# A change to a kernel

A Trainium2 kernel in raw Bass. Each change is traced through the code before it is run; then its result is given, and at the end why.

## The inputs

The reference program's inputs, by name, type and shape:

~~~text
L0_attn_a_x: float32 [8, 512, 256]
L0_attn_a_Wq: float32 [256, 256]
L0_attn_a_Wk: float32 [256, 256]
L0_attn_a_Wv: float32 [256, 256]
L0_attn_a_Wo: float32 [256, 256]
L0_attn_a_Wbeta: float32 [16, 256]
L0_attn_a_rms_weight: float32 [256]
L0_attn_b_wq: float32 [256, 256]
L0_attn_b_bq: float32 [256]
L0_attn_b_wk: float32 [256, 256]
L0_attn_b_bk: float32 [256]
L0_attn_b_wv: float32 [256, 256]
L0_attn_b_bv: float32 [256]
L0_attn_b_wo: float32 [256, 256]
L0_attn_b_bo: float32 [256]
L0_ffn_W_exp: float32 [256, 1024]
L0_ffn_b_exp: float32 [1024]
L0_ffn_up_weights: float32 [10, 512, 2, 2]
L0_ffn_up_bias: float32 [1024]
L0_ffn_down_weights: float32 [10, 512, 2, 2]
L0_ffn_W_con: float32 [1024, 256]
L0_ffn_b_con: float32 [256]
L0_ffn_down_bias: float32 [256]
L1_attn_a_log_dt: float32 [256]
L1_attn_a_log_A_real: float32 [256, 32]
L1_attn_a_A_imag: float32 [256, 32]
L1_attn_a_C_real: float32 [256, 32]
L1_attn_a_C_imag: float32 [256, 32]
L1_attn_a_W: float32 [256, 256]
L1_attn_a_b: float32 [256]
L1_attn_b_W_in: float32 [256, 1288]
L1_attn_b_conv_w: float32 [768, 4]
L1_attn_b_conv_b: float32 [768]
L1_attn_b_dt_bias: float32 [8]
L1_attn_b_A_log: float32 [8]
L1_attn_b_norm_w: float32 [512]
L1_attn_b_W_out: float32 [512, 256]
L1_ffn_weight: float32 [256, 256]
L1_ffn_gate_w: float32 [8, 256]
L1_ffn_lora_U: float32 [8, 16, 256]
L1_ffn_lora_V: float32 [8, 256, 16]
~~~

## The kernel

This version passes the check below. Parts that the changes do not touch are left out, as marked.

~~~python
from contextlib import ExitStack
import concourse.bass as bass
from concourse import mybir
ALU = mybir.AluOpType
ACT = mybir.ActivationFunctionType
F32 = mybir.dt.float32
F32R = mybir.dt.float32r
AX = mybir.AxisListType
P = 128
B, S, D = 8, 512, 256
TPB = S // P
NT = B * TPB
# ... lines 13 to 41 left out
    def sem(self, name, ctx=None):
        handle = self.nc.alloc_semaphore(name)
        self.sems.append(handle)
        return handle
# ... lines 46 to 50 left out
def spread(ap, shape, axis):
    return ap.unsqueeze(axis).broadcast_to(shape)
# ... lines 53 to 201 left out
class FeedForward:
# ... lines 203 to 219 left out
        sem = lambda n: core.sem(f"{tag}_{n}")
# ... lines 221 to 313 left out
    def vector(self, dve, between, after_rows=lambda b, j: None):
        nc, core, bf, psT, psY, NH = self.nc, self.core, self.bf, self.psT, self.psY, self.NH
        tt = nc.vector.tensor_tensor
        def split_up(k):
            nc.vector.tensor_copy(self.up_hi[:, k, :], bf.up[:, k, :]).then_inc(self.up_hi_done, 1)
            dve.wait_ge(self.up_hi_done, k + 1)
            tt(self.up_lo[:, k, :], bf.up[:, k, :], self.up_hi[:, k, :], ALU.subtract).then_inc(self.up_done, 1)
        def split_down(n):
# ... lines 322 to 324 left out
            tt(self.down[:, half, 1, :], bf.down[:, half, :], self.down[:, half, 0, :],
               ALU.subtract).then_inc(self.down_done, 1)
        def rest_of_turned(b):
            for k in range(KD):
                dve.wait_ge(self.x_hi_done, KD * b + k + 1)
                tt(self.x_lo[:, k, :], psT[k], self.x_hi[:, k, :], ALU.subtract).then_inc(self.x_lo_done, 1)
        def parts_of_hidden(b, m):
# ... lines 332 to 336 left out
            tt(self.h_lo[:, m, :], self.h[:, n % self.RING, :], self.h_hi[:, m, :],
               ALU.subtract).then_inc(self.h_lo_done, 1)
# ... lines 339 to 408 left out
def mixture_stage(nc, core, mx, tag, beside=None, out=None):
    with ExitStack() as ctx:
# ... lines 411 to 422 left out
        sem = lambda n: core.sem(f"{tag}_{n}", ctx)
# ... lines 424 to 532 left out
        def _(dve):
# ... lines 534 to 549 left out
            for b in range(B):
# ... lines 551 to 555 left out
                nc.vector.tensor_tensor(gate[:], pair[:, :, :, ER:], spread(gmax[:], [P, 2, 2, G], 3),
                                        ALU.subtract).then_inc(shifted, 1)
# ... lines 558 to 564 left out
                nc.vector.scalar_tensor_tensor(gate4, gate4, 1.0 / R_LORA, spread(gsum[:], [P, TPB, G], 2),
# ... lines 566 to 569 left out
                for h in range(2):
                    nc.vector.tensor_tensor(
                        tg[:, 2 * h:2 * h + 2, :].rearrange("p t (e r) -> p t e r", e=G),
                        pair[:, h, :, 0:ER].rearrange("p t (e r) -> p t e r", e=G),
                        spread(gate[:, h], [P, 2, G, R_LORA], 3), ALU.mult).then_inc(tg_done, 1)
# ... lines 575 to 610 left out
class ConvTaps:
# ... lines 612 to 707 left out
    def vector(self, nc, dve, b, j):
# ... lines 709 to 711 left out
        tt, ts, stt = nc.vector.tensor_tensor, nc.vector.tensor_scalar, nc.vector.scalar_tensor_tensor
        f3 = [f[:, q, :].rearrange("p (t i) -> p t i", i=NI) for q in range(4)]
        over_i = lambda t: spread(t, [P, NMT, NI], 2)
        ix = spread(idx[:, NJ:], [P, NMT, NI], 1)
        HALF = NMT // 2
        half = lambda u: slice(u * HALF, (u + 1) * HALF)
        over_j = lambda t, u: spread(t[:, half(u)], [P, HALF, NJ], 2)
        jx = spread(idx[:, 0:NJ], [P, HALF, NJ], 1)
# ... lines 720 to 723 left out
        def cmul(o_re, o_im, a_re, a_im, b_re, b_im, s0, s1):
            step(tt(s0, a_re, b_re, ALU.mult))
            step(tt(s1, a_im, b_im, ALU.mult))
            step(tt(o_re, s0, s1, ALU.subtract))
# ... lines 728 to 730 left out
        at = (b, j)
        if at == (0, 3):
# ... lines 733 to 735 left out
            step(stt(DR, AR, -1.0, DT, ALU.mult, ALU.mult))
# ... lines 737 to 739 left out
            step(tt(FR, TURN, RN, ALU.subtract))
# ... lines 741 to 750 left out
        if at == (1, 4):
            step(tt(f[:, 0, :], f[:, 0, :], f[:, 2, :], ALU.subtract))
# ... lines 753 to 757 left out
        if b == 2 and j > 2:
            step(tt(g_im[:, half(j - 3)], g_im[:, half(j - 3)], g_re[:, half(j - 3)], ALU.subtract))
# ... lines 760 to 776 left out
        if at == (3, 4):
            cmul(T0, T1, NRE, NIM, AR, ABS, RN, FR)
            step(stt(NRE, T0, 2.0, DEN, ALU.mult, ALU.mult))
            step(stt(NIM, T1, 2.0, DEN, ALU.mult, ALU.mult))
# ... lines 781 to 784 left out
        if at == (4, 2):
            step(tt(self.f_re[:], f3[0], f3[1], ALU.subtract))
# ... lines 787 to 790 left out
        if at == (5, 0):
            step(stt(self.f_im[:], f3[0], -1.0, f3[1], ALU.mult, ALU.subtract))
# ... lines 793 to 841 left out
def conv_stage(nc, core, lc, tag):
    with ExitStack() as ctx:
# ... lines 844 to 852 left out
        sem = lambda n: core.sem(f"{tag}_{n}", ctx)
        xn_done, f_ps, prod_done, part_done, y_done, c_ps, g_done, o_ps, xb_done, x_done, bn_done = (
            sem("xn_done"), sem("f_ps"), sem("prod_done"), sem("part_done"), sem("y_done"), sem("c_ps"),
            sem("g_done"), sem("o_ps"), sem("xb_done"), sem("x_done"), sem("bn_done"))
# ... lines 857 to 860 left out
        def _(act):
# ... lines 862 to 871 left out
            for i in range(PAIRS):
                if i + 1 < PAIRS:
                    normalize(i + 1)
                for u in range(2 * KD):
# ... lines 876 to 879 left out
                    nc.scalar.activation(g[:, i % 2, b, k, :], psY[:, u % 2, :], ACT.Gelu).then_inc(g_done, 1)
        @block.tensor
        def _(pe):
# ... lines 883 to 893 left out
            def inverse(i, u):
# ... lines 895 to 898 left out
                pe.wait_ge(g_done, max(4 * i + u - 1, 0))
# ... lines 900 to 905 left out
            def project(i, b):
                pe.wait_ge(g_done, 4 * i + KD * (b + 1))
# ... lines 908 to 1004 left out
def distance_attention_stage(nc, core, bf, tag, wq, wk, bq, bk, wv, bv, wo, bo, sel):
    with ExitStack() as ctx:
# ... lines 1007 to 1033 left out
        on = sbf("on", [P, TPB, D])
# ... lines 1035 to 1049 left out
        sem = lambda n: core.sem(f"{tag}_{n}", ctx)
# ... lines 1051 to 1090 left out
        def at(b, per, c):
            r, k = b
            return k * per + c if r is None else r * (2 * per) + (k * per + c)
# ... lines 1094 to 1457 left out
        def _(pool):
# ... lines 1459 to 1468 left out
            def finish_split(b, own, p):
# ... lines 1470 to 1478 left out
                nc.gpsimd.tensor_tensor(parts[:, p % 2, 2, :], rest[:], parts[:, p % 2, 1, :],
                                        ALU.subtract).then_inc(split_done, 1)
# ... lines 1481 to 1510 left out
        def _(dve):
# ... lines 1512 to 1532 left out
            def take_projection(b, own, p):
# ... lines 1534 to 1544 left out
                tt(rest[:], raw[:], parts[:, p % 2, 0, :], ALU.subtract).then_inc(rest_done, 1)
            def first_length(b, own):
# ... lines 1547 to 1551 left out
                tt(r, ps, lens[:, 0, :], ALU.subtract).then_inc(ring_out, 1)
            def other_lengths(b, own):
# ... lines 1554 to 1557 left out
                tt(lens[:, 2, :], r, lens[:, 1, :], ALU.subtract).then_inc(len_done, 1)
# ... lines 1559 to 1567 left out
            def norm_rows(b, own, j):
# ... lines 1569 to 1574 left out
                tt(on[:, j, :].rearrange("p (h d) -> p h d", h=NH), heads_ps[:, :, 0:HD],
                   spread(rec[:], [P, NH, HD], 2), ALU.mult).then_inc(ring_out, 1)
# ... lines 1577 to 1683 left out
DI = 512
HM, PM = 8, 64
# ... lines 1686 to 1689 left out
class StateSpaceWeights:
    def __init__(self, core, w_in, conv_w, conv_b, dt_bias, a_log, norm_w, w_out, upto):
        sb = core.sbuf
        WIN = 2 * DI + 2 * NST + HM
        self.win = sb("sw_win", [P, KD, WIN])
        self.win_hi, self.win_lo = core.halves("sw_win_hi", [P, KD, WIN]), core.halves("sw_win_lo", [P, KD, WIN])
        self.wdt = core.halves("sw_wdt", [P, KD, 2, HM])
        self.wout = sb("sw_wout", [P, KI, D])
        self.cw = sb("sw_cw", [P, NCT, TAPS])
        self.cb = sb("sw_cb", [P, NCT])
        self.nw = sb("sw_nw", [P, KI])
        self.dtb = sb("sw_dtb", [P, HM])
        self.neg_a = sb("sw_neg_a", [P, HM])
        self.tri = sb("sw_tri", [P, P])
        self.loaded = core.sem("sw_loaded")
        self.win_hi_done, self.win_done = core.sem("sw_win_hi_done"), core.sem("sw_win_done")
        self.wdt_hi_done, self.wdt_done = core.sem("sw_wdt_hi_done"), core.sem("sw_wdt_done")
        self.sources = (w_in, conv_w, conv_b, dt_bias, a_log, norm_w, w_out, upto)
    def load(self, sp):
        w_in, conv_w, conv_b, dt_bias, a_log, norm_w, w_out, upto = self.sources
        for dst, src in ((self.win[:], w_in.rearrange("(k p) n -> p k n", p=P)),
                         (self.wout[:], w_out.rearrange("(k p) n -> p k n", p=P)),
                         (self.cw[:], conv_w), (self.cb[:], conv_b), (self.nw[:], norm_w),
                         (self.dtb[:], dt_bias.unsqueeze(0).broadcast_to([P, HM])),
                         (self.neg_a[:], a_log.unsqueeze(0).broadcast_to([P, HM])), (self.tri[:], upto)):
            sp.dma_start(dst, src).then_inc(self.loaded, 16)
    def scalar(self, nc, act, b):
        k = b - 2
        if k in range(KD):
            act.wait_ge(self.loaded, 128)
            nc.scalar.activation(self.win_hi[:, k, :], self.win[:, k, :], ACT.Identity).then_inc(self.win_hi_done, 1)
    def vector(self, nc, dve, b):
        k = b - 3
        if k in range(KD):
            dve.wait_ge(self.win_hi_done, k + 1)
            nc.vector.tensor_tensor(self.win_lo[:, k, :], self.win[:, k, :], self.win_hi[:, k, :],
                                    ALU.subtract).then_inc(self.win_done, 1)
        if b == B - 3:
            steps = self.win[:, :, 2 * DI + 2 * NST:]
            nc.vector.tensor_copy(self.wdt[:, :, 0, :], steps).then_inc(self.wdt_hi_done, 1)
            dve.wait_ge(self.wdt_hi_done, 1)
            nc.vector.tensor_tensor(self.wdt[:, :, 1, :], steps, self.wdt[:, :, 0, :],
                                    ALU.subtract).then_inc(self.wdt_done, 1)
def state_space_stage(nc, core, tag, sw):
    with ExitStack() as ctx:
        WIN = 2 * DI + 2 * NST + HM
        sbf = lambda n, s: core.sbuf(f"{tag}_{n}", s, ctx)
        win_hi, win_lo, wout, cw, cb, nw, dtb, neg_a, tri = (
            sw.win_hi, sw.win_lo, sw.wout, sw.cw, sw.cb, sw.nw, sw.dtb, sw.neg_a, sw.tri)
        xn = sbf("xn", [P, TPB, D])
        x_hi = core.halves(f"{tag}_x_hi", [P, KD, S], ctx)
        x_lo = core.halves(f"{tag}_x_lo", [P, KD, S], ctx)
        padded = sbf("padded", [P, NCT, TAPS - 1 + S])
        xbc2 = sbf("xbc", [P, 2, NCT, S])
        z2 = sbf("z", [P, 2, TPB, DI])
        dv2 = sbf("dv", [P, 2, 11, TPB, HM])
        xdt = sbf("xdt", [P, 2, DI])
        xdec = sbf("xdec", [P, 2, DI])
        b_tok = sbf("b_tok", [P, 2, NST])
        gm = sbf("gm", [P, 2, P])
        lt = sbf("lt", [P, 2, HM, P])
        st = sbf("st", [P, DI])
        st2 = sbf("st2", [P, DI])
        yo = sbf("yo", [P, DI])
        y = sbf("y", [P, TPB, DI])
        ybn = sbf("ybn", [P, TPB, 6])
        ymv = sbf("ymv", [P, TPB, 2])
        yr = sbf("yr", [P, TPB])
        yT = sbf("yT", [P, 2, KI, P])
        psP = core.psum(f"{tag}_psP", [P, 2, 512], ctx)
        psX = core.psum(f"{tag}_psX", [P, 512], ctx)
        psG = core.psum(f"{tag}_psG", [P, 512], ctx)
        psDT = psG[:, D:D + 2 * TPB * HM]
        psC = core.psum(f"{tag}_psC", [P, 2, 512], ctx)
        psY = core.psum(f"{tag}_psY", [P, 512], ctx)
        psO = core.psum(f"{tag}_psO", [P, 512], ctx)
        sem = lambda n: core.sem(f"{tag}_{n}", ctx)
        loaded, cleared, scaled = sw.loaded, sem("cleared"), sem("scaled")
        a_exp = sem("a_exp")
        xn_done, tr_done, x_hi_done, x_lo_done = sem("xn_done"), sem("tr_done"), sem("x_hi_done"), sem("x_lo_done")
        p_ps, p_done, tap, conv_done, silu_done = sem("p_ps"), sem("p_done"), sem("tap"), sem("conv_done"), sem("silu_done")
        dt_ps, dt_step, dt_act, cs_ps = sem("dt_ps"), sem("dt_step"), sem("dt_act"), sem("cs_ps")
        x_ps, g_ps, c_ps = sem("x_ps"), sem("g_ps"), sem("c_ps")
        xdt_done, xdec_done, g_done, l_done, lexp_done, m_done = (
# ... lines 1774 to 1779 stand in the diff
        block = ctx.enter_context(nc.Block())
        NP_ = NCT + TPB
        (XD, AB, RL, DT, A, CS, TOT, DIF, EOUT, DEC, ETOT) = range(11)
        def batches(front, back):
            front()
            for b in range(B):
                back(b, b % 2, min(2, B - 1 - b))
        @block.tensor
        def _(pe):
            def turn_rows(b, k):
                if b:
                    pe.wait_ge(p_done, b * NP_)
                if k == 0:
                    pe.wait_ge(xn_done, b * TPB + TPB)
                for j in range(TPB):
                    last = nc.tensor.transpose(psP[:, k, j * P:(j + 1) * P], xn[:, j, k * P:(k + 1) * P],
                                               core.ident[:])
                last.then_inc(tr_done, 1)
            def project(b, v, p):
                if p == 0:
                    pe.wait_ge(x_lo_done, b * KD + 1)
                    pe.wait_ge(x_hi_done, b * KD + KD)
                elif p >= 2:
                    pe.wait_ge(p_done, b * NP_ + (p - 1))
                out = psP[:, p % 2, :]
                if p < NCT:
                    cols = slice(DI + p * P, DI + (p + 1) * P)
                    for k in range(KD):
                        nc.tensor.matmul(out, win_hi[:, k, cols], x_hi[:, k, :], start=(k == 0), stop=False)
                        nc.tensor.matmul(out, win_lo[:, k, cols], x_hi[:, k, :], start=False, stop=False)
                    if p == 0:
                        pe.wait_ge(x_lo_done, b * KD + KD)
                    for k in range(KD):
                        last = nc.tensor.matmul(out, win_hi[:, k, cols], x_lo[:, k, :], start=False, stop=(k == KD - 1))
                else:
                    rows = slice((p - NCT) * P, (p - NCT + 1) * P)
                    for k in range(KD):
                        nc.tensor.matmul(out, x_hi[:, k, rows], win_hi[:, k, 0:DI], start=(k == 0), stop=False)
                        nc.tensor.matmul(out, x_hi[:, k, rows], win_lo[:, k, 0:DI], start=False, stop=False)
                        last = nc.tensor.matmul(out, x_lo[:, k, rows], win_hi[:, k, 0:DI], start=False, stop=(k == KD - 1))
                last.then_inc(p_ps, 1)
            def project_dt(b):
                for j in range(TPB):
                    rows = slice(j * P, (j + 1) * P)
                    both, first = psDT[:, j * 2 * HM:(j + 1) * 2 * HM], psDT[:, j * 2 * HM:j * 2 * HM + HM]
                    for k in range(KD):
                        nc.tensor.matmul(both, x_hi[:, k, rows], sw.wdt[:, k].rearrange("p u h -> p (u h)"),
                                         start=(k == 0), stop=(k == KD - 1), skip_group_check=True)
                    for k in range(KD):
                        last = nc.tensor.matmul(first, x_lo[:, k, rows], sw.wdt[:, k, 0, :], start=False,
                                                stop=(k == KD - 1), skip_group_check=True)
                last.then_inc(dt_ps, 1)
            def sum_dt(b, v):
                steps = dv2[:, v, A].rearrange("p c h -> p (c h)")
                pe.wait_ge(dt_step, b * 8 + 5)
                nc.tensor.matmul(psO[:, 64:64 + TPB * HM], tri[:], steps, start=True, stop=True)
                nc.tensor.matmul(psO[:, 128:128 + TPB * HM], core.ones[:], steps,
                                 start=True, stop=True).then_inc(cs_ps, 1)
            def front():
                for k in range(KD):
                    turn_rows(0, k)
                pe.wait_ge(loaded, 128)
                pe.wait_ge(sw.win_done, KD)
                pe.wait_ge(sw.wdt_done, 1)
                for p in range(2):
                    project(0, 0, p)
                project_dt(0)
                for p in range(2, NCT):
                    project(0, 0, p)
                sum_dt(0, 0)
                for p in range(NCT, NP_):
                    project(0, 0, p)
            def back(b, u, more):
                at = lambda per, c: b * per + c
                xbc, dv = xbc2[:, u], dv2[:, u]
                if more:
                    for k in range(KD):
                        turn_rows(b + 1, k)
                pe.wait_ge(silu_done, at(NCT, NCT))
                pe.wait_ge(dt_step, at(8, 8))
                def chunk_inputs(c):
# ... lines 1861 to 1870 left out
                    if c:
                        pe.wait_ge(g_done, at(TPB, c))
# ... lines 1873 to 1883 left out
                    for h in range(HM):
# ... lines 1885 to 1888 left out
                for c in range(TPB):
# ... lines 1890 to 1911 left out
                    if more and c == 0:
                        pe.wait_ge(g_done, at(TPB, 2))
                        project_dt(b + 1)
                    pe.wait_ge(m_done, at(TPB, c + 1))
                    if b or c:
                        pe.wait_ge(y_done, at(TPB, c))
                    for h in range(HM):
                        last = nc.tensor.matmul(psY[:, h * PM:(h + 1) * PM], lt[:, c % 2, h, :],
                                                xdt[:, c % 2, h * PM:(h + 1) * PM], start=True, stop=True)
                    last.then_inc(yd_ps, 1)
                def turn_gated(j):
                    pe.wait_ge(yz_done, at(TPB, j + 1))
# ... lines 1924 to 1949 left out
        def _(act):
# ... lines 1951 to 1962 left out
            def take_projection(b, v, p):
# ... lines 1964 to 1969 left out
                else:
                    a(z2[:, v, p - NCT, :], psP[:, p % 2, :], ACT.Silu).then_inc(p_done, 1)
# ... lines 1972 to 1991 left out
                silu(0, 0, 0)
                silu(0, 0, 1)
                for p in range(NCT, NP_):
                    take_projection(0, 0, p)
                    silu(0, 0, 2 + p - NCT)
                normalise(1)
            def back(b, u, more):
                at = lambda per, c: b * per + c
                dv = dv2[:, u]
                if more:
                    take_rows(b + 1)
                act.wait_ge(dt_step, at(8, 8))
                for o, i in ((EOUT, CS), (DEC, DIF), (ETOT, TOT)):
                    a(dv[:, o], dv[:, i], ACT.Exp).then_inc(dt_act, 1)
                def decays(n):
                    act.wait_ge(c_ps, at(TPB, n + 1))
                    if b or n >= 2:
                        act.wait_ge(yd_ps, at(TPB, max(n - 1, 0)))
                    for h in range(HM):
                        last = a(lt[:, n % 2, h, :], psC[:, h // 4, (h % 4) * P:(h % 4 + 1) * P], ACT.Relu,
                                 bias=dv[:, CS, n, h:h + 1], scale=-1.0)
                    last.then_inc(l_done, 1)
                    act.wait_ge(l_done, at(TPB, n + 1))
                    a(lt[:, n % 2], lt[:, n % 2], ACT.Exp, scale=-1.0).then_inc(lexp_done, 1)
                decays(0)
                for c in range(TPB):
                    if more and c < 2:
                        take_projection(b + 1, 1 - u, 2 * c)
                    if more and c == 0:
                        take_projection(b + 1, 1 - u, 1)
                    if more and c >= 2:
                        take_projection(b + 1, 1 - u, 2 + c)
                    if c + 1 < TPB:
                        decays(c + 1)
                    if more and c == 1:
                        take_projection(b + 1, 1 - u, 3)
                    if more == 2 and c == TPB - 1:
                        normalise(b + 2)
                def take_gated(j):
                    act.wait_ge(yT_ps, at(TPB, j + 1))
                    if b or j >= 2:
                        act.wait_ge(o_ps, at(TPB, max(j - 1, 0)))
                    a(yT[:, j % 2], psX[:].rearrange("p (k q) -> p k q", k=KI), ACT.Identity).then_inc(yT_done, 1)
                take_gated(0)
                act.wait_ge(ymv_done, at(TPB, TPB))
                a(yr[:], ymv[:, :, 1], ACT.Sqrt, bias=core.eps[:]).then_inc(yroot_done, 1)
                take_gated(1)
                if more:
                    softplus(b + 1, 1 - u)
                    take_projection(b + 1, 1 - u, NCT)
                    take_projection(b + 1, 1 - u, NCT + 1)
                take_gated(2)
                if more:
                    for c in range(4):
                        silu(b + 1, 1 - u, c)
                    take_projection(b + 1, 1 - u, NCT + 2)
                take_gated(3)
                if more:
                    silu(b + 1, 1 - u, 4)
                    take_projection(b + 1, 1 - u, NCT + 3)
                    silu(b + 1, 1 - u, 5)
            batches(front, back)
        @block.gpsimd
        def _(pool):
            tt = nc.gpsimd.tensor_tensor
            nc.gpsimd.memset(padded[:, :, 0:TAPS - 1], 0.0).then_inc(cleared, 1)
            heads = lambda tile: tile.rearrange("p (h q) -> p h q", h=HM)
            for b in range(B):
                at = lambda per, c: b * per + c
                dv = dv2[:, b % 2]
                for c in range(TPB):
                    if c == 0:
                        pool.wait_ge(dt_act, at(6, 6))
                    if c + 1 < TPB:
                        pool.wait_ge(xdt_done, at(TPB, c + 1))
                        if b or c >= 2:
                            pool.wait_ge(st_ps, at(TPB - 1, max(c - 1, 0)))
                        tt(heads(xdec[:, c % 2, :]), heads(xdt[:, c % 2, :]),
                           spread(dv[:, DEC, c, :], [P, HM, PM], 2), ALU.mult).then_inc(xdec_done, 1)
                    if 0 < c < TPB - 1:
# ... lines 2072 to 2080 stand in the diff
            heads = lambda tile: tile.rearrange("p (h q) -> p h q", h=HM)
            dve.wait_ge(loaded, 128)
            def convolve(b, v, c):
                dve.wait_ge(p_done, b * NP_ + (c + 1))
                src, o = padded[:, c], xbc2[:, v, c, :]
                for j in range(TAPS - 1):
                    if j:
                        dve.wait_ge(tap, b * (NCT * (TAPS - 2)) + (c * (TAPS - 2) + j))
                    last = stt(o, src[:, j:j + S], cw[:, c, j:j + 1], o, ALU.mult, ALU.add)
                    last.then_inc(tap if j < TAPS - 2 else conv_done, 1)
            def dt_biased(b, v):
                dv = dv2[:, v]
                dve.wait_ge(dt_ps, b + 1)
                raw = psDT.rearrange("p (c u h) -> p c u h", u=2, h=HM)
                tt(dv[:, XD], raw[:, :, 0, :], spread(dtb[:], [P, TPB, HM], 1), ALU.add).then_inc(dt_step, 1)
                dve.wait_ge(dt_step, b * 8 + 1)
                tt(dv[:, XD], raw[:, :, 1, :], dv[:, XD], ALU.add).then_inc(dt_step, 1)
                dve.wait_ge(dt_step, b * 8 + 2)
                ts(dv[:, RL], dv[:, XD], 0.0, None, ALU.max).then_inc(dt_step, 1)
            def dt_decay(b, v):
                dv = dv2[:, v]
                dve.wait_ge(dt_step, b * 8 + 3)
                dve.wait_ge(dt_act, b * 6 + 3)
                dve.wait_ge(a_exp, 1)
                tt(dv[:, DT], dv[:, RL], dv[:, AB], ALU.add).then_inc(dt_step, 1)
                dve.wait_ge(dt_step, b * 8 + 4)
                stt(dv[:, A], dv[:, DT], -1.0, spread(neg_a[:], [P, TPB, HM], 1), ALU.mult, ALU.mult).then_inc(dt_step, 1)
            def dt_sums(b, v):
                dv = dv2[:, v]
                dve.wait_ge(cs_ps, b + 1)
                cs = psO[:, 64:64 + TPB * HM].rearrange("p (c h) -> p c h", h=HM)
                tot = psO[:, 128:128 + TPB * HM].rearrange("p (c h) -> p c h", h=HM)
                nc.vector.tensor_copy(dv[:, CS], cs).then_inc(dt_step, 1)
                nc.vector.tensor_copy(dv[:, TOT], tot).then_inc(dt_step, 1)
                dve.wait_ge(dt_step, b * 8 + 7)
                tt(dv[:, DIF], dv[:, TOT], dv[:, CS], ALU.subtract).then_inc(dt_step, 1)
            def rest_of_rows(b):
                for k in range(KD):
                    dve.wait_ge(x_hi_done, b * KD + k + 1)
                    tt(x_lo[:, k, :], psP[:, k, :], x_hi[:, k, :], ALU.subtract).then_inc(x_lo_done, 1)
            def front():
                rest_of_rows(0)
                for k in range(KI):
                    ts(wout[:, k, :], wout[:, k, :], nw[:, k:k + 1], None, ALU.mult).then_inc(scaled, 1)
                dve.wait_ge(cleared, 1)
                dt_biased(0, 0)
                for c in range(NCT):
                    convolve(0, 0, c)
                    if c == 2:
                        dt_decay(0, 0)
                    if c == 3:
                        dt_sums(0, 0)
            def back(b, u, more):
                at = lambda per, c: b * per + c
                dv = dv2[:, u]
                def chunk_inputs(c):
                    dve.wait_ge(x_ps, at(TPB, c + 1))
                    if c >= 2:
                        dve.wait_ge(yd_ps, at(TPB, c - 1))
                        dve.wait_ge(xdec_done, at(TPB - 1, c - 1))
                    elif b:
                        dve.wait_ge(yd_ps, at(TPB, 0))
                    tt(heads(xdt[:, c % 2, :]), heads(psX[:]), spread(dv[:, DT, c, :], [P, HM, PM], 2),
                       ALU.mult).then_inc(xdt_done, 1)
                    dve.wait_ge(g_ps, at(TPB, c + 1))
                    if c >= 2:
                        dve.wait_ge(st_ps, at(TPB - 1, c - 1))
                    nc.vector.tensor_copy(b_tok[:, c % 2, :], psG[:, 0:NST])
                    tt(gm[:, c % 2, :], psG[:, NST:2 * NST], tri[:], ALU.mult).then_inc(g_done, 1)
                def output_from_state(c):
                    dve.wait_ge(yo_ps, at(TPB - 1, c))
                    dve.wait_ge(dt_act, at(6, 6))
                    tt(heads(yo[:]), heads(psO[:]), spread(dv[:, EOUT, c, :], [P, HM, PM], 2),
                       ALU.mult).then_inc(yo_done, 1)
                def state(c):
                    dve.wait_ge(st_ps, at(TPB - 1, c + 1))
                    if c:
                        dve.wait_ge(st_step, at(TPB - 2, c))
                        tt(st[:], psX[:], st2[:], ALU.add).then_inc(st_done, 1)
                    else:
                        nc.vector.tensor_copy(st[:], psX[:]).then_inc(st_done, 1)
                def output(c):
                    dve.wait_ge(yd_ps, at(TPB, c + 1))
                    if c:
                        dve.wait_ge(yo_done, at(TPB - 1, c))
                        tt(y[:, c, :], psY[:], yo[:], ALU.add).then_inc(y_done, 1)
                    else:
                        if b:
                            dve.wait_ge(yT_ps, at(TPB, 0))
                        nc.vector.tensor_copy(y[:, c, :], psY[:]).then_inc(y_done, 1)
                    dve.wait_ge(y_done, at(TPB, c + 1))
# ... lines 2172 to 2183 stand in the diff
                    output(c)
                    if more and c == 0:
                        dt_biased(b + 1, 1 - u)
# ... lines 2187 to 2192 stand in the diff
                dve.wait_ge(yroot_done, at(1, 1))
                nc.vector.reciprocal(yr[:], yr[:]).then_inc(yr_done, 1)
                dve.wait_ge(yr_done, at(1, 1))
                for j in range(TPB):
                    t = at(TPB, j)
                    if more and j < 3:
                        convolve(b + 1, 1 - u, 3 + j)
                    dve.wait_ge(o_ps, at(TPB, j + 1))
                    stt(core.X[:, t, :], psG[:, 0:D], yr[:, j:j + 1], core.X[:, t, :], ALU.mult, ALU.add).then_inc(x_done, 1)
                    if more and j == 0:
                        dt_decay(b + 1, 1 - u)
                    if more and j == 2:
                        dt_sums(b + 1, 1 - u)
                    dve.wait_ge(x_done, at(TPB, j + 1))
                    nc.vector.bn_stats(core.bn[:, t, :], core.X[:, t, :])
            batches(front, back)
CT = 16
NCB = P // CT
AL = 32
EPS_D = 1e-6
def delta_inputs(nc, core, tag, x, ident, w_qk, w_vb, feat, tok_nbk, beside, cleared):
    with ExitStack() as ctx:
        sbf = lambda n, s: core.sbuf(f"{tag}_{n}", s, ctx)
        NB = 2 * TPB
        wqk = sbf("wqk", [P, KD, 2 * D])
        wvb = sbf("wvb", [P, KD, D + NH])
        xn = sbf("xn", [P, 4, D])
        xnT = sbf("xnT", [P, 2, KD, S])
        qk = sbf("qk", [P, 2, 4, 2 * D])
        nbk = sbf("nbk", [P, 2, 4, D])
        beta = sbf("beta", [P, 2, 4, NH])
        sqr = sbf("sqr", [P, 2, 2 * D])
        ss = sbf("ss", [P, 2, 4 * 2 * NH])
        parts = [sbf(f"part{n}", [P, 2, 4, P // CT, 4, CT]) for n in range(4)]
        psT = core.psum(f"{tag}_psT", [P, 2, 512], ctx)
        psA = core.psum(f"{tag}_psA", [P, 3, 512], ctx)
        psN = core.psum(f"{tag}_psN", [P, 2, 512], ctx)
        psB = core.psum(f"{tag}_psB", [P, 512], ctx)
        sem = lambda n: core.sem(f"{tag}_{n}", ctx)
        qk_in, vb_in = sem("qk_in"), sem("vb_in")
        xn_done, tr_done, xnT_done = sem("xn_done"), sem("tr_done"), sem("xnT_done")
        b_ps, a_ps, v_ps, n_ps = sem("b_ps"), sem("a_ps"), sem("v_ps"), sem("n_ps")
        beta_done, silu_done, v_done = sem("beta_done"), sem("silu_done"), sem("v_done")
        sq_done, ss_done, root_done, inv_step = sem("sq_done"), sem("ss_done"), sem("root_done"), sem("inv_step")
        norm_done, nbk_done, act_put, dve_put = sem("norm_done"), sem("nbk_done"), sem("act_put"), sem("dve_put")
        nbk_stored = [sem(f"nbk_stored{u}") for u in range(2)]
        stored = [sem(f"stored{u}") for u in range(2)]
        x_in = [sem(f"x_in{n}") for n in range(2 + TPB - 1)]
        ident_in, const_done, stats_done, mean_done, deviation_done, inverse_done, scale_done = (
            sem("ident_in"), sem("const_done"), sem("stats_done"), sem("mean_done"), sem("deviation_done"),
            sem("inverse_done"), sem("scale_done"))
        block = ctx.enter_context(nc.Block())
        K_, Q_, N_, V_ = range(4)
        def rows_of(t, part):
            byj = t.rearrange("p (b j) -> p b j", j=TPB)
            return (byj[:, 0:4, 0], byj[:, 4:8, 0], byj[:, :, 1:])[part]
        def scale_parts(eng_op, part):
            mean, var = (rows_of(core.mv[:, :, q], part) for q in range(2))
            return eng_op(rows_of(core.rstd[:], part), rows_of(core.shift[:], part), mean, var)
        def place(n, which, k):
            out = parts[which][:, n // 2 % 2, 2 * (n % 2):2 * (n % 2) + 2]
            return out.rearrange("p i c (b k) t -> p k i b c t", k=KD)[:, k]
        def columns(ps):
            return ps.rearrange("p (i b c t) -> p i b c t", i=2, b=2, t=CT)
        @block.sync
        def _(sp):
            x_from = x.rearrange("b (j p) d -> j p b d", p=P)
            x_to = core.X[:].rearrange("p (b j) d -> p j b d", j=TPB)
            sp.dma_start(x_to[:, 0, 0:4], x_from[0][:, 0:4]).then_inc(x_in[0], 16)
            sp.dma_start(core.ident[:], ident).then_inc(ident_in, 16)
            sp.dma_start(wqk[:], w_qk.rearrange("(k p) n -> p k n", p=P)).then_inc(qk_in, 16)
            sp.dma_start(x_to[:, 0, 4:8], x_from[0][:, 4:8]).then_inc(x_in[1], 16)
            sp.dma_start(wvb[:], w_vb.rearrange("(k p) n -> p k n", p=P)).then_inc(vb_in, 16)
            for j in range(1, TPB):
                sp.dma_start(x_to[:, j], x_from[j]).then_inc(x_in[1 + j], 16)
            rows = tok_nbk.rearrange("(j p) g i f -> j p i g f", p=P)
            def store(n, which):
                j = n // 2
                for i in (2 * (n % 2), 2 * (n % 2) + 1):
                    sp.dma_start(feat[which].rearrange("(j c) p i n -> j i p c n", j=TPB)[j][i],
# ... lines 2273 to 2451 left out
        def _(dve):
# ... lines 2453 to 2487 left out
            for n in range(NB + 1):
                if n == 1:
                    scales(2)
                if n:
# ... lines 2492 to 2499 left out
                    for q in range(4):
                        q3 = qk[:, u, q, :].rearrange("p (h d) -> p h d", d=HD)
                        tt(q3, q3, spread(inv[:, q, :], [P, 2 * NH, HD], 2), ALU.mult).then_inc(norm_done, 1)
# ... lines 2503 to 2534 left out
    def at(self, per, n):
        return self.n * per + n
# ... lines 2537 to 2549 left out
def delta_scan(nc, core, tag, kx, feat, tok_nbk, wo, rms_w, masks, beside):
    with ExitStack() as ctx:
# ... lines 2552 to 2594 left out
        sem = lambda n: core.sem(f"{tag}_{n}", ctx)
# ... lines 2596 to 2882 left out
        def _(dve):
            tt, stt, red = nc.vector.tensor_tensor, nc.vector.scalar_tensor_tensor, nc.vector.tensor_reduce
# ... lines 2885 to 2894 left out
            def solve(ch):
# ... lines 2896 to 2898 left out
                for p in range(CT // 2):
# ... lines 2900 to 2919 left out
                    if nx == 2:
                        step(n)
                        own_col = window(al, at(lo + 1, lo), [[AL, nt - 1], [1, 1]])
                        stt(own_col, window(bg, CT + s + (lo + 1) * Q, [[Q, nt - 1], [1, 1]]),
# ... lines 2924 to 2928 left out
            def tile_add(y, u):
# ... lines 2930 to 2933 left out
                stt(core.X[:, t, :], (psY, al)[u][:, 0:D], r[:, u:u + 1], core.X[:, t, :], ALU.mult,
# ... lines 2935 to 2944 left out
            def turn(ch, more):
# ... lines 2946 to 2952 left out
                if ch.n:
                    ch.wait(dve, x_ps, 1, 1)
                    tt(residual, vT[:, :, ch.u], psX, ALU.subtract).then_inc(wt_done, 1)
# ... lines 2956 to 2959 left out
                tt(qkm[:, ch.n % 2].rearrange("p j i t -> p (j i) t"), blocks(psQ), spread(causal[:], [P, G * G, CT], 1),
# ... lines 2961 to 3052 left out
    par, before, own = delta_constants()
# ... lines 3054 to 3084 left out
~~~

## The check

Each version is built for the chip and then run in the instruction-level simulator with its race detector on. The run must end, and the outputs must be finite and agree with the reference within bounds. A version can fail by a data race, a semaphore race, a deadlock, NaN or inf, wrong values, a read of memory that it has not written, or a refusal by the build. The simulator fills memory that was never written with NaN and refuses most reads of bytes that still belong to an earlier tile. The race detector takes semaphore waits and drains, with what follows from them, as order. Queue order serves between TensorE's matmuls and transposes, except in the row-tile case below; on another engine it does not order a compute instruction's write after an earlier compute instruction's read, whatever the distance. It also counts as data races, when nothing orders them, two engines on one PSUM bank and 32-partition quadrant, reads included; two matmuls from different row tiles of one tiling mode into one bank and quadrant; and two Pool instructions in which different Q7 cores both read or both write the same 16 partitions, the cores being counted from each operand's start partition. A wait on an engine's compute instruction covers its earlier compute instructions. Most reads of SBUF or PSUM bytes last written under another tensor's name are refused, padding included.

## Change 1, to the kernel above

~~~diff
--- before.py
+++ after.py
@@ -1774,6 +1774,7 @@
             sem("xdt_done"), sem("xdec_done"), sem("g_done"), sem("l_done"), sem("lexp_done"), sem("m_done"))
         yo_ps, yd_ps, st_ps, yo_done, y_done, st_done, st_step = (
             sem("yo_ps"), sem("yd_ps"), sem("st_ps"), sem("yo_done"), sem("y_done"), sem("st_done"), sem("st_step"))
+        yc_done = sem("yc_done")
         ybn_done, ymv_done, yroot_done, yr_done, yz_done = (
             sem("ybn_done"), sem("ymv_done"), sem("yroot_done"), sem("yr_done"), sem("yz_done"))
         yT_ps, yT_done, o_ps, x_done = sem("yT_ps"), sem("yT_done"), sem("o_ps"), sem("x_done")
@@ -2072,9 +2073,10 @@
                         pool.wait_ge(st_done, at(TPB - 1, c))
                         tt(heads(st2[:]), heads(st[:]), spread(dv[:, ETOT, c, :], [P, HM, PM], 2),
                            ALU.mult).then_inc(st_step, 1)
-                    pool.wait_ge(lexp_done, at(TPB, c + 1))
-                    pool.wait_ge(g_done, at(TPB, c + 1))
-                    tt(lt[:, c % 2], lt[:, c % 2], spread(gm[:, c % 2, :], [P, HM, P], 1), ALU.mult).then_inc(m_done, 1)
+                    pool.wait_ge(ymv_done, at(TPB, c + 1))
+                    nc.gpsimd.tensor_scalar(y[:, c, :], y[:, c, :], ymv[:, c, 0:1], None, ALU.subtract).then_inc(yc_done, 1)
+                    pool.wait_ge(yc_done, at(TPB, c + 1))
+                    tt(y[:, c, :], y[:, c, :], z2[:, b % 2, c, :], ALU.mult).then_inc(yz_done, 1)
         @block.vector
         def _(dve):
             tt, ts, stt = nc.vector.tensor_tensor, nc.vector.tensor_scalar, nc.vector.scalar_tensor_tensor
@@ -2172,12 +2174,15 @@
                     nc.vector.bn_stats(ybn[:, c, :], y[:, c, :]).then_inc(ybn_done, 1)
                     dve.wait_ge(ybn_done, at(TPB, c + 1))
                     nc.vector.bn_aggr(ymv[:, c, :], ybn[:, c, :]).then_inc(ymv_done, 1)
-                    dve.wait_ge(ymv_done, at(TPB, c + 1))
-                    stt(y[:, c, :], y[:, c, :], ymv[:, c, 0:1], z2[:, u, c, :], ALU.subtract, ALU.mult).then_inc(yz_done, 1)
                 if more:
                     rest_of_rows(b + 1)
+                def masked(c):
+                    dve.wait_ge(lexp_done, at(TPB, c + 1))
+                    dve.wait_ge(g_done, at(TPB, c + 1))
+                    tt(lt[:, c % 2], lt[:, c % 2], spread(gm[:, c % 2, :], [P, HM, P], 1), ALU.mult).then_inc(m_done, 1)
                 chunk_inputs(0)
                 chunk_inputs(1)
+                masked(0)
                 for c in range(TPB):
                     if c + 1 < TPB:
                         state(c)
@@ -2187,6 +2192,7 @@
                     if c + 2 < TPB:
                         chunk_inputs(c + 2)
                     if c + 1 < TPB:
+                        masked(c + 1)
                         output_from_state(c + 1)
                         if more:
                             convolve(b + 1, 1 - u, c)
~~~

### Trace

1. Hunks in order.
- Hunk 1: new semaphore `yc_done`.
- Hunk 2: Pool loses the mask multiply on `lt` with its waits on `lexp_done` and `g_done`. It gains a subtract and a multiply on `y[:, c, :]`, reading `ymv` and `z2`, and incrementing `yc_done` and `yz_done`.
- Hunk 3: DVE loses `wait_ge(ymv_done)` and the `stt` on `y`. It gains `masked(c)`, which touches `lt`, `gm` and `m_done`, and the call `masked(0)`.
- Hunk 4: `masked(c + 1)` in the DVE chunk loop, before `output_from_state(c + 1)`.

2. Legality. The new Pool operands `y`, `ymv` and `z2` are all `sbf` tensors, so Pool touches no PSUM. Shapes are [128, 512] with a [128, 1] scalar. All start at partition 0, so each Q7 core stays on its own 16 partitions. On DVE, `lt[:, c % 2]` is [P, 8, 128], `gm` is spread to the same shape, and both inputs start in quadrant 0. One semaphore is added and no memory. The values are unchanged: (y − mean) · z.

3. Counts, with TPB = 4. `m_done` gets `masked(0)` plus c+1 = 1, 2, 3, so 4 per batch, matching PE's `at(TPB, c + 1)`. `yz_done` and `yc_done` get one per Pool trip, 4 per batch. `turn_gated` waits for `yz_done >= 4b + j + 1`, which matches. Each semaphore has a single incrementing engine.

4. Can `masked` block in a cycle? DVE order for b=0: `chunk_inputs(0)`, `chunk_inputs(1)`, `masked(0)`, `state(0)`, `output(0)`, `dt_biased(1)`, `chunk_inputs(2)`, `masked(1)`, `output_from_state(1)`, `convolve`.
- `masked(0)` needs `lexp_done >= 1` from `decays(0)`. ACT reaches it after `take_rows(1)`, and DVE's `rest_of_rows(1)` stands before it.
- `masked(1)` needs `decays(1)`, which follows `take_projection(1, ·, 0)` and `(1, ·, 1)`. The waits inside `take_projection`, and most of PE's lines 1861 to 1911, are left out.
- For c≥1, PE's psY matmul already waited on `y_done >= at(TPB, c)` and `m_done`, and DVE's `output(c)` blocked on it. `masked(c)` now blocks slightly earlier, ahead of `output_from_state(c)`, `convolve(b+1, ·, c−1)` and `state(c)`.
- `decays(c)` would have to need one of those three. `decays(2)` follows `take_projection(2)` and waits for `yd_ps >= 1`. `decays(3)` follows projections 3 and 4 and waits for `yd_ps >= 2`, which `masked(1)` releases.

No printed wait closes a cycle here.

5. Can Pool block in a cycle? At trip c, Pool issues `xdec(c)`, then `st2` for c = 1, 2, then waits for `ymv_done >= 4b + c + 1`.
- Trip 0: `xdec(0)` needs `xdt_done >= 1`. DVE's `state(0)` needs `st_ps >= 1`, which can follow `xdec(0)`. Then `output(0)` gives `ymv_done = 1`.
- `chunk_inputs(2)` waits for `xdec_done >= 1`, already met.
- Trip 1: Pool issues `xdec(1)` and `st2` (`st_done >= 1`), which release `state(1)`. `output(1)` then gives `ymv_done = 2`.
- Trip 3 only waits for `ymv_done >= 4`.

Pool always issues what DVE needs before it blocks, so this chain ends.

6. `lt` and `gm`.
- `masked(c)` reads `lt` after the `lexp_done` wait, and reads `gm` after the `g_done >= c + 1` wait on its own engine.
- ACT's rewrite in `decays(n)` waits for `yd_ps >= n − 1`, and that matmul followed `m_done`.
- `gm[:, 0]` is rewritten in `chunk_inputs(2)` after `yd_ps >= 1`, which follows `m_done >= 1` and so the read in `masked(0)`.
- For b>0 and c<2, `yd_ps >= 4b` covers the earlier batch.

7. `y` on Pool.
- The subtract waits on `ymv_done`. That increment comes from `bn_aggr`, which followed `ybn_done` and so the read of `y` by `bn_stats`.
- The multiply waits on `yc_done`.
- In the next batch, `output(0)` waits for `yT_ps >= 4b`, which follows `yz_done >= 4b`. Later writes of `y`, `ybn` and `ymv` on DVE stand behind that wait.

8. The moved read of `z2[:, b % 2, c, :]`. The writer is ACT: `a(z2[:, v, p - NCT, :], psP, Silu).then_inc(p_done, 1)`. Does Pool know this write is done?
- For b=0, Pool waits for `dt_act >= 6`. Those Exp instructions are in `back(0)`, after the `z2` writes in ACT's `front`, and a wait on an engine's compute instruction covers its earlier compute instructions.
- For b≥1, the writes stand at the end of `back(b−1)`, before the Exps that give `6b + 6`.
- The overwrite for b+2 comes in `back(b+1)`, after `take_gated(3)` of batch b waited for `yT_ps >= 4b + 4`. That follows `yz_done >= 4b + 4`, so the read is ordered on both sides.

9. Waits that left with the removed Pool block. Pool's `xdec` write is guarded by `st_ps`, and `dv` reads by `dt_act`; neither used the removed waits.
- `st2` is written at c=2 after `st_done >= 3b + 2`, which is `state(1)`, its reader.
- At c=1 of the next batch, `st_done >= 3b + 1` covers `state(2)` of the batch before.
- `xdt` rewrite for b>0, c<2 waits only for `yd_ps >= 4b`, and that wait formerly reached Pool through `m_done`. It no longer does so directly: DVE now raises `m_done`. The Pool readers are `xdec(2)` of batch b−1 (slot 0) and `xdec(1)` (slot 1). `chunk_inputs(3)` waits for `xdec_done >= 2`, covering `xdec(1)`. `state(2)` waits for `st_ps >= 3`, and the final loop waits for `o_ps`, which descends from `turn_gated` and `yz_done`; these cover `xdec(2)`. The PE lines linking these are left out.

10. `st`. Pool reads `st` for `st2`, and DVE's `state(c)` rewrites it after `st_step >= 2b + c`. `state(0)` of the next batch follows the `st_step` wait in `state(2)`. PE's reads of `st` are in omitted lines; the diff changes neither `st_done` nor `st_ps`.

11. The wait that left with the removed DVE block, `dve.wait_ge(ymv_done, at(TPB, c + 1))`. It ordered later DVE work after `bn_aggr(c)`.
- `ybn[:, c]`, read by `bn_aggr`, is rewritten one batch later, behind `yroot_done`, which follows ACT's wait for `ymv_done >= 4b + 4`.
- PSUM: `masked` touches none.
- `dv[:, u]` is rewritten by `dt_biased(b + 2)` after `output(0)` of batch b+1, whose `yT_ps` wait covers all Pool reads of batch b.

12. Pool neighbours. `xdec(c+1)` follows the `y` multiply of trip c on a different tensor. The subtract and multiply on the same rows have `yc_done` between them, and every operand starts at partition 0, so no two cores share 16 partitions.

13. Weighing. No printed line shows a race, a count mismatch or a cycle. The riskiest new access is Pool's read of `z2`, closed by `pool.wait_ge(dt_act, at(6, 6))` before it and by the `yT_ps` wait in `take_gated` after it. The remaining risk is a deadlock through the omitted `take_projection` and PE waits, where `masked(c + 1)` now precedes `convolve` and `output_from_state`. The forecast is a pass.

Verdict before the run: it passes the check (chance of passing: 77 in 100).

### Result

The version passed the check. It also gave the right result on a Trainium2 chip.

## Why change 1 passed

A near version was refused by the build:

~~~text
ValueError: I-28936: Engine Pool is invalid for TensorScalarPtr instruction. Must be DVE. A scalar_tensor_tensor runs only on the Vector engine (DVE), and the compiler refuses the program. Use nc.vector.scalar_tensor_tensor
  line 3086, in kernel: hybrid_layers_program(nc, **args)
  line 3044, in hybrid_layers_program: state_space_stage(nc, core, "s1", sw)
  line 2054, in state_space_stage: @block.gpsimd
  line 2076, in _: nc.gpsimd.scalar_tensor_tensor(y[:, c, :], y[:, c, :], ymv[:, c, 0:1], z2[:, b % 2, c, :],
~~~

From that version to this one:

~~~diff
--- before.py
+++ after.py
@@ -1775,4 +1775,5 @@
         yo_ps, yd_ps, st_ps, yo_done, y_done, st_done, st_step = (
             sem("yo_ps"), sem("yd_ps"), sem("st_ps"), sem("yo_done"), sem("y_done"), sem("st_done"), sem("st_step"))
+        yc_done = sem("yc_done")
         ybn_done, ymv_done, yroot_done, yr_done, yz_done = (
             sem("ybn_done"), sem("ymv_done"), sem("yroot_done"), sem("yr_done"), sem("yz_done"))
@@ -2074,6 +2075,7 @@
                            ALU.mult).then_inc(st_step, 1)
                     pool.wait_ge(ymv_done, at(TPB, c + 1))
-                    nc.gpsimd.scalar_tensor_tensor(y[:, c, :], y[:, c, :], ymv[:, c, 0:1], z2[:, b % 2, c, :],
-                                                   ALU.subtract, ALU.mult).then_inc(yz_done, 1)
+                    nc.gpsimd.tensor_scalar(y[:, c, :], y[:, c, :], ymv[:, c, 0:1], None, ALU.subtract).then_inc(yc_done, 1)
+                    pool.wait_ge(yc_done, at(TPB, c + 1))
+                    tt(y[:, c, :], y[:, c, :], z2[:, b % 2, c, :], ALU.mult).then_inc(yz_done, 1)
         @block.vector
         def _(dve):
~~~

The weakest place was the gating of `y`, which the change moves from DVE to Pool. On DVE it was one fused `stt(y, y, ymv, z2, ALU.subtract, ALU.mult)`. The near version carried that form over as `nc.gpsimd.scalar_tensor_tensor(...)`, and the build refused I-28936. The rule comes from the message: a `scalar_tensor_tensor` runs only on DVE.

The passing version splits the work into `nc.gpsimd.tensor_scalar(..., ALU.subtract)` and `tt(..., ALU.mult)`; the build accepted both, the `[128, 1]` scalar `ymv[:, c, 0:1]` included.

The split creates a write and then a read of `y[:, c, :]` on one engine. `pool.wait_ge(yc_done, at(TPB, c + 1))` orders them, counting 1 to 4 in batch 0 and 29 to 32 in batch 7. The Trainium skill's GPSIMD Engine Reference says that an instruction's completion holds back only what waits on its semaphore, not the next Pool instruction. A version without that wait: not run.

The other orders come from the code. `pool.wait_ge(ymv_done, at(TPB, c + 1))` puts the subtract after `bn_stats` has read `y` and `bn_aggr` has written `ymv`. `pool.wait_ge(dt_act, at(6, 6))` covers ACT's earlier Silu writes of `z2`. `turn_gated` still waits on `yz_done`, now raised by the Pool multiply.

The trace in hindsight. One detail is false: step 9 says the `xdt` rewrite for b>0, c<2 waits only for `yd_ps >= 4b`, but `chunk_inputs` first waits on `x_ps` as well; the step's conclusion stands. Steps 3, 5, 7 and 8 decided it. Step 2 checked memory, shape and partitions but never asked whether Pool accepts `tensor_scalar` with a `[128, 1]` scalar, though whether Pool accepts the instruction is the question on which the near version's `scalar_tensor_tensor` was refused; the build settles it. Steps 4, 5, 9 and 10 rested on left-out PE and `take_projection` lines. Steps 7, 8 and 11 take `yT_ps` to follow `yz_done`, though the increment is left out. Step 8 takes `dt_act >= 6` to be the three Exps in `back`, though `softplus` is left out. The run ended without a race, which settles the deadlock doubt of step 13 and the `xdt` order of step 9.

To carry over. When a DVE instruction moves to Pool, check first that Pool accepts the instruction itself: `scalar_tensor_tensor` is refused there. When it is split in two on the same tile, check that a semaphore wait or an explicit drain stands between the halves and that the last half raises the semaphore the consumers count.
